# A change to a kernel

A Trainium2 kernel in Tile. Each change is traced through the code before it is run; then its result is given, and at the end why.

## The inputs

From the reference program:

~~~python
kernel_name = 'mk_cond_seq_d1_seqx_r2_a43de0'
~~~

The reference program's inputs, by name, type and shape:

~~~text
x: float32 [16, 512, 512]
cond_1024: float32 [16, 512]
mask_BxSxSx11_ik0: int32 [16, 512, 512, 11]
L0_cond_W_self: float32 [512, 1024]
L0_cond_b_self: float32 [512]
L0_cond_w_bias: float32 [11]
L0_cond_b_bias: float32 []
L0_cond_Wq: float32 [2, 512, 512]
L0_cond_bq: float32 [2, 512]
L0_cond_Wk: float32 [2, 512, 512]
L0_cond_bk: float32 [2, 512]
L0_cond_Wout: float32 [2, 16, 32, 512]
L0_cond_bout: float32 [2, 512]
~~~

## The kernel

This version passes the check below. Parts that the changes do not touch are left out, as marked.

~~~python
from contextlib import ExitStack
import concourse.bass as bass
import concourse.tile as tile
from concourse import mybir
from concourse._compat import with_exitstack
F32 = mybir.dt.float32
I32 = mybir.dt.int32
AF = mybir.ActivationFunctionType
ALU = mybir.AluOpType
AX = mybir.AxisListType
P = 128
NEG = -9000000000000000.0
# ... lines 13 to 33 left out
):
    nc = tc.nc
    B, F, N = xT.shape
    NG, L = adj.shape[3], adj.shape[4]
    H, DH = 16, 32
    C = F // P
    HL = P // DH
    NT = N // P
    BM = B * NG
    S = 2 * NG
    W = H * S
    ND = NG - 1
    WD = H * 2 * ND
    R = P // HL
    HN = (N - NG) // 2
    SCALE = float(1.0 / DH**0.5)
    PSUM = bass.MemoryType.PSUM
    DRAM = bass.MemoryType.DRAM
    const = ctx.enter_context(tc.tile_pool(name="const", bufs=1))
    dram = ctx.enter_context(tc.tile_pool(name="dram", bufs=1, space=DRAM))
    late = ctx.enter_context(tc.tile_pool(name="late", bufs=1))
    load = ctx.enter_context(tc.tile_pool(name="load", bufs=2))
    sfp = ctx.enter_context(tc.tile_pool(name="sfp", bufs=3))
# ... lines 57 to 64 stand in the diff
    qw = const.tile([P, C, B], F32, name="qw")
    qwD = const.tile([P, 2, B], F32, name="qwD")
    wb_sb = const.tile([P, L], F32, name="wb_sb")
    bb_sb = const.tile([P, 1], F32, name="bb_sb")
    kvn = const.tile([P, C, BM], F32, name="kvn")
    near = [const.tile([P, C, WD], F32, tag=f"g{i}", name=f"g{i}") for i in range(2)]
    own = const.tile([P, HL - 1, 2], F32, name="own")
    cq_d = dram.tile([B, H, 2, NG], F32, name="cq_d")
    EARLY = 5
    parts_of = ((0, EARLY), (EARLY, B))
    vw_d = [dram.tile([2, C, (hi - lo) * NG, P], F32, name=f"vw_d{lo}") for lo, hi in parts_of]
    bd_d = [dram.tile([C, hi - lo, 32, HL + 1, DH], F32, name=f"bd_d{lo}") for lo, hi in parts_of]
    g_d = dram.tile([C * C, P, B - 2, WD // C], F32, name="g_d")
    nz_d = dram.tile([B, N], F32, name="nz_d")
    xs, xns, rss, adjs, nzs, sfs, cqs, gs, vds, ves = [{} for _ in range(10)]
    adds, fulls, wts, outs, held, conds, prods = {}, {}, {}, [], [None] * 3, {}, {}
    sums, parts, done = {}, {}, {}
    ksums, fsums, terms, weighs, smalls, cqD, nzD, outsum, outt, whole = [{} for _ in range(10)]
    def behind(one, other):
        if other is not None:
            info = mybir.DependencyInfo(mybir.DependencyClass.Sync, mybir.DependencyReason.DATA)
            tc.add_manual_dep(one.ins, other.ins.name, info, reason="loads in turn")
    def load_x(b, ks=range(C), ins=None):
        if ks[0] == 0:
            if b % 4 == 3:
                t = late.tile([P, B, HL, 2, ND], F32, tag="st", name=f"x{b}").rearrange("p b h d m -> p (b h d m)")
                xs[b] = t[:, : C * N].rearrange("p (c n) -> p c n", c=C)
            else:
                xs[b] = load.tile([P, C, N], F32, tag=f"x{b % 4}", name=f"x{b}", bufs=1)
        at = slice(ks[0], ks[-1] + 1)
        behind(nc.sync.dma_start(xs[b][:, at], xT[b].rearrange("(c p) n -> p c n", p=P)[:, at]), ins)
    def load_xn(b, h, ins=None, js=slice(0, 2)):
        if js.start == 0:
            xns[b, h] = load.tile([P, 2, F], F32, tag="xn", name=f"xn{b}_{h}")
        rows = xn[b].rearrange("(p h j) f -> p h j f", h=2, j=2)[:, h]
        behind(nc.sync.dma_start(xns[b, h][:, js], rows[:, js]), ins)
    def load_adj(b, h, ins=None, ts=slice(0, 2)):
        if ts.start == 0:
            adjs[b, h] = load.tile([P, 2, S * L], I32, tag="adj", name=f"adj{b}_{h}", bufs=3)
        a = adj[b, h * 2 * P : (h + 1) * 2 * P].rearrange("(t p) d m l -> p t (d m l)", p=P)
        behind(nc.sync.dma_start(adjs[b, h][:, ts], a[:, ts]), ins)
    def load_cq(b, ins=None):
        cqs[b] = load.tile([P, 2, HL, S], F32, tag="cq", name=f"cq{b}")
        for p in range(2):
            behind(nc.sync.dma_start(
                cqs[b][bass.ts(p, P // 2)].rearrange("p c h m -> p (c h m)"),
                cq_d[b : b + 1, bass.ts(p, H // 2)].rearrange("b h d m -> b (h d m)").partition_broadcast(P // 2),
            ), ins if p == 0 else None)
    def load_keys(b, ks=range(C), ins=None):
        if ks[0] == 0:
            gs[b] = const.tile([P, C, WD], F32, tag=f"g{b % 2}", name=f"g{b}", bufs=1)
        src = g_d[:, :, b - 2]
        at = slice(C * ks[0], C * (ks[-1] + 1))
        to = gs[b].rearrange("p c (a w) -> p (c a) w", a=C)[:, at]
        behind(nc.sync.dma_start(to, src.rearrange("x p w -> p x w")[:, at]), ins)
    def load_values(b, ins=None, home=None):
        pool, tag = home or (gp, "vd")
        vds[b] = pool.tile([P, 2, HL + 1, DH], F32, tag=tag, name=f"vd{b}", bufs=1)
        for a in range(HL):
            of = bd_d[b >= EARLY][a // 2 * 2 : a // 2 * 2 + 2, b if b < EARLY else b - EARLY]
            behind(nc.sync.dma_start(
                vds[b][bass.ts(a, R)].rearrange("p c j g -> p c (j g)"), of.rearrange("c r j g -> r c (j g)")
# ... lines 127 to 137 left out
    def apart(b, home=None):
        pool, tag = home or (gp, "ve")
        ves[b] = pool.tile([P, 2, HL - 1, 2, DH], F32, tag=tag, name=f"ve{b}", bufs=1)
        for c in range(2):
            nc.gpsimd.tensor_mul(
                ves[b][:, c], vds[b][:, c, 1:HL].unsqueeze(2).to_broadcast([P, HL - 1, 2, DH]),
                own.unsqueeze(3).to_broadcast([P, HL - 1, 2, DH]),
            )
    def blocks(n):
# ... lines 147 to 149 left out
        for e in range(HL):
            for i in range(2):
                j = (e * S) // 32 + i
                for d in range(2):
                    lo = max(e * S + d * NG, 32 * j)
                    hi = min(e * S + (d + 1) * NG, 32 * j + 32)
                    if lo < hi:
                        m, r = lo - e * S - d * NG, lo - 32 * j
                        found.append((bb[:, r : r + hi - lo, j], vv[d, :, m : m + hi - lo, e]))
        return found
    def spill(n, queue=nc.sync):
        for _ in range(n):
            queue.dma_start(*copies.pop(0))
# ... lines 163 to 170 left out
    def store_nz(b):
        nc.sync.dma_start(nz_d[b].rearrange("(p j) -> p j", j=4), rss.pop((b, "flag")))
    def load_nz(b, ins=None):
        nzs[b] = load.tile([P, N], F32, tag="nz", name=f"nz{b}")
        behind(nc.sync.dma_start(nzs[b], nz_d[b : b + 1].partition_broadcast(P)), ins)
    def row_sums(b):
        t = rss[b] = load.tile([P, 2, F], F32, tag="xn", name=f"rx{b}")[:, 0]
        nc.gpsimd.tensor_add(t, xs[b][:, 0], xs[b][:, 1])
# ... lines 179 to 185 stand in the diff
        nc.vector.tensor_scalar(nzs[b], ps[:, :N], 0.0, None, ALU.not_equal)
    def weight_sums():
        (a11, a12), (a21, a22) = [[ws_v[:, 2 * j : 2 * j + 2, bass.ts(i, F // 2)] for j in range(2)] for i in range(2)]
        s1, s2, s3, s4 = (ws_s[:, i] for i in range(4))
        nc.gpsimd.tensor_add(s1, a21, a22)
# ... lines 191 to 193 left out
    def half(l):
        return slice(NG + l * HN, NG + (l + 1) * HN)
    def x_block(b, j, l):
        return xs[b][:, 2 * j : 2 * j + 2, half(l)]
    def x_sum(b, n):
        if b > 0:
            t = xsum.tile([P, 2, HN], F32, tag=f"t{n}", name=f"t{b}_{n}")
        else:
            if n == 1:
                held[0] = sfp.tile([P, C, N], F32, tag="sf", name="t0")
            t = held[0][:, n - 1, : 2 * HN].rearrange("p (k n) -> p k n", k=2)
        sums[b, n] = t
        one, two = {
# ... lines 207 to 211 left out
        done["xsum"] = nc.gpsimd.tensor_sub(t, one, two)
    def product(b, n):
# ... lines 214 to 218 left out
            5: (0, lambda: sums[b, 1]),
            6: (1, lambda: sums[b, 2]),
            7: (2, lambda: sums[b, 3]),
        }[n]
        x = x()
# ... lines 224 to 230 stand in the diff
                    at = i * P + a * P // 2
                    if isinstance(w, tuple):
                        lhs = ws_v[:, 2 * w[1] + k, bass.ds(w[0] * F // 2 + at, P // 2)]
                    else:
                        lhs = ws_s[:, w, k, bass.ds(at, P // 2)]
                    to = parts[b, home][bass.ts(a, P // 2)]
                    nc.tensor.matmul(
                        to[:, bass.ts(i, HN)], lhs, x[:, k], start=first and i + k == 0,
                        stop=last and i + k == 2, skip_group_check=True,
                    )
                    if last and i + k == 2:
                        nc.tensor.matmul(
                            to[:, 2 * HN :], lhs, x[:, k, : 512 - 2 * HN], start=False, stop=True, skip_group_check=True
                        )
    def partial(b, f, l):
        to = block(b, f, l)
        for i in range(2):
            done["partial"] = nc.vector.scalar_tensor_tensor(
                to[:, i], nzs[b][:, half(l)], qw[:, 2 * f + i, b : b + 1], parts[b, "a"][:, bass.ts(i, HN)],
                ALU.mult, ALU.add,
            )
    def block(b, f, l):
        return sfs[b][:, 2 * f : 2 * f + 2, half(l)]
    def joined(b, key, f, l):
        done["joined"] = nc.vector.tensor_add(
            block(b, f, l), parts[b, key][:, : 2 * HN].rearrange("p (i n) -> p i n", i=2), block(b, f, l)
# ... lines 257 to 260 left out
    def mask_mul(b, h, labels=range(11)):
        a = adjs[b, h].rearrange("p t (m l) -> p (t m) l", l=L)
        if labels[0] == 0:
            prods[b, h] = (msk if h == 0 or b == 0 else xsum).tile(
                [P, 2 * S, L + 1], F32, tag="prod", name=f"prod{b}_{h}", bufs=1
# ... lines 266 to 273 left out
    def mask_count(b, h):
        a = adjs[b, h]
        cond = msk.tile([P, 2 * S], F32, tag="cond", name=f"cond{b}_{h}")
        done["count"] = nc.vector.tensor_reduce(cond, a.rearrange("p t (m l) -> p (t m) l", l=L), AX.X, ALU.add)
        nc.gpsimd.tensor_scalar(prods[b, h][:, :, L], cond, 0.0, NEG, ALU.is_le, ALU.mult)
    def mask_sum(b, h):
        add = conds[b, h] = msk.tile([P, 2 * S], F32, tag="add", name=f"add{b}_{h}")
        done["masks"] = nc.vector.tensor_reduce(add, prods.pop((b, h)), AX.X, ALU.add)
        adds[b, h] = msk.tile([P, HL, S], F32, tag=f"both{h}", name=f"both{b}_{h}")
    def mask_spread(b, h, quarters=range(4)):
        add = conds[b, h]
        for a in quarters:
            p, u = bass.ts(a // 2, P // 2), a % 2
            done["spread"] = nc.scalar.copy(
                adds[b, h][p].rearrange("p (t u) m -> p t u m", u=2)[:, :, u],
                add[bass.ts(u, P // 2)].rearrange("p (t m) -> p t m", t=2),
            )
# ... lines 291 to 294 left out
    def key_sum(b, n, engine=nc.gpsimd):
# ... lines 296 to 298 left out
        elif n < 3:
            ksums[b, n] = xsum.tile([P, 2, 2, WD // HL], F32, tag=f"k{n}", name=f"k{b}_{n}")
        to, one, two = {
# ... lines 302 to 306 left out
        done["ksum"] = engine.tensor_sub(to, one, two)
    def feat_sum(b, n, engine=nc.gpsimd):
        if n < 4:
            fsums[b, n] = xsum.tile([P, 2, N // 2], F32, tag=f"f{n}", name=f"f{b}_{n}")
# ... lines 311 to 313 left out
        to, one, two = {
# ... lines 315 to 318 left out
        done["fsum"] = engine.tensor_sub(to, one, two)
    def pair(name, n):
        return ps_s.tile([P, HL, N // 2], F32, tag=f"s{n % 2}", name=name, bufs=1)
    def wide(t):
        return t[:, :, : HL * S]
    def score_terms(slot, of, keys, ks, first=0, groups=range(4)):
        for g in groups:
            for k in ks:
                for p in range(2):
                    nc.tensor.matmul(
                        slot(g)[bass.ts(p, P // 2), : HL * S].rearrange("p (h m) -> p h m", m=NG)[:, :, 1:],
                        of(k)[:, bass.ds(first + g * P // 2, P // 2)],
                        keys(k, p).rearrange("p (h m) -> p h m", m=ND),
                        start=False, stop=k == ks[-1], skip_group_check=True,
                    )
    def score_product(b, n):
        of, keys, to = {
# ... lines 336 to 343 left out
        score_terms(lambda g: terms[b, to][:, g], lambda k: of[:, k], lambda k, q: keys[:, k, q], range(2))
# ... lines 345 to 348 left out
    def split(t):
        return t.rearrange("p g (h m) -> p g h m", m=S)
# ... lines 351 to 353 left out
    def seed_d(b):
        terms[b, "d"] = pair(f"ps_d{b}", b + 1)
        nc.scalar.activation(split(wide(terms[b, "d"])), by_node(b, 0), AF.Copy)
    def seed_c(b):
        terms[b, "c"] = accs.tile([P, HL, N // 2], F32, tag="c", name=f"ps_c{b}")
        nc.scalar.activation(wide(terms[b, "c"]), cqD[b].unsqueeze(1).to_broadcast([P, HL, HL * S]), AF.Copy)
    def full_block(b, c, l):
        t = (msk, xsum)[c].tile([P, 2 * S, L + 1], F32, tag="prod", name=f"full{b}_{c}{l}", bufs=1)
        t = whole[c, l] = t.rearrange("p m l -> p (m l)")[:, : HL * HL * S].rearrange("p (g w) -> p g w", g=HL)
        nc.gpsimd.tensor_add(split(t), cqs[b][:, c].unsqueeze(1).to_broadcast([P, HL, HL, S]), by_node(b, l))
    def seed_block(b, c, l, tiles):
        terms[c, l] = tiles
        n = HL // len(tiles)
        for i, t in enumerate(tiles):
# ... lines 368 to 374 left out
    def weigh_plain(b, c, l, i=0):
# ... lines 376 to 380 left out
        mx = soft.tile([P, n, per // HL], F32, tag="mx", name=f"mx{b}_{c}{l}{i}")
        nc.vector.tensor_reduce(mx, f, AX.X, ALU.max)
        at = weighs[b, c, l][:, bass.ts(i, n)]
# ... lines 384 to 387 left out
    def total_part(b, c, l, i):
        f = weighs[b, c, l][:, bass.ts(i, 2)].rearrange("p g (h m) -> p (g h) m", m=NG)
        sm = soft.tile([P, per // 2], F32, tag="sm", name=f"sm{b}_{c}{l}{i}")
        smalls[i] = terms[c, l][i][:, 0, bass.ds(HL * S, per // 2)] if i else sm
        nc.vector.tensor_reduce(sm, f, AX.X, ALU.add)
        nc.vector.reciprocal(smalls[i], sm)
    def normal_part(b, c, l, i, engine):
        f = weighs[b, c, l][:, bass.ts(i, 2)].rearrange("p g (h m) -> p (g h) m", m=NG)
        engine.tensor_mul(f, f, smalls.pop(i).unsqueeze(2).to_broadcast([P, per // 2, NG]))
# ... lines 397 to 400 left out
    def key_bias(b):
        cqD[b] = msk.tile([P, HL * S], F32, tag="cqD", name=f"cqD{b}", bufs=1)
        c0, c1 = (cqs[b][:, c].rearrange("p h m -> p (h m)") for c in range(2))
        nc.gpsimd.tensor_sub(cqD[b], c1, c0)
    def new_block(b, c, l):
        t = weighs[b, c, l] = soft.tile([P, HL, HL * S], F32, tag="w", name=f"w{b}_{c}{l}", bufs=4)
        return t
    def taken(b, c, l, ins=None):
        behind(nc.scalar.activation(new_block(b, c, l), wide(terms[b, "a"]), AF.Copy), ins)
    def masked(b, c, l):
        t = split(weighs[b, c, l])
        done["masked"] = nc.gpsimd.tensor_add(t, t, by_node(b, l))
    def lowered(b, c, l):
        done["lowered"] = nc.vector.tensor_add(
            split(new_block(b, c, l)), split(wide(terms[b, "a"])), by_node(b, l)
        )
    def joined_with(b, key, c, l):
        t = weighs[b, c, l]
        done["mixed"] = nc.vector.tensor_add(t, wide(terms[b, key]), t)
    def heads(t):
        return t.rearrange("p g (h m) -> p (g h) m", m=NG)
    per = HL * H // 2
    def weigh(b, c, l, engine=None):
        f = heads(weighs[b, c, l])
        if engine is None:
            mx = terms[b + (c < l), "d"][:, 2 * c + l, bass.ds(HL * S, per)]
        else:
            mx = soft.tile([P, per], F32, tag="mx", name=f"mx{b}_{c}{l}")
# ... lines 429 to 433 left out
    def total(b, c, l):
        sm = smalls[b, c, l] = soft.tile([P, per], F32, tag="sm", name=f"sm{b}_{c}{l}")
        nc.vector.tensor_reduce(sm, heads(weighs[b, c, l]), AX.X, ALU.add)
        done["sum"] = nc.vector.reciprocal(sm, sm)
    def normal(b, c, l):
        f = heads(weighs[b, c, l])
        done["normal"] = nc.gpsimd.tensor_mul(
            f, f, smalls.pop((b, c, l)).unsqueeze(2).to_broadcast([P, per, NG])
        )
    def turn(b, c, l):
        if b not in wts:
            wts[b] = work.tile([P, 2, 2, W], F32, tag="wt", name=f"wt{b}")
        done["turn"] = nc.vector.transpose(wts[b][:, c, l], weighs.pop((b, c, l)).rearrange("p g w -> p (g w)"))
    def new_outs(b, homes=None):
        homes = homes or ((accs, "f0"), (accs, "f1"), (accs, "c"))
        tiles = [
            pool.tile([P, 1 + (tag[0] != "f"), 512], F32, tag=tag, name=f"ps_o{b}_{tag}", bufs=1) for pool, tag in homes
# ... lines 451 to 457 left out
    def attend(b, spans=((0, 0, 2 * HL), (1, 0, 2 * HL)), banks=range(HL)):
        ve = ves[b].rearrange("p c j i g -> p c (j i g)")
        pairs, ones = ((1, 2, 1), (5, 2, 3)), ((0, 1, 0), (3, 1, 2), (4, 1, 2), (7, 1, 4))
        runs = (ones, spans[:1]), (pairs, spans), (ones, spans[1:])
        for c, lo, hi, at, n, j in [(*span, *of) for group, those in runs for span in those for of in group]:
            for a in banks:
                r = bass.ts(a, R)
                nc.tensor.matmul(
                    outsum[b][a][bass.ds(at // 2 * DH, n * DH), bass.ds(c * N // 2 + lo * R, (hi - lo) * R)].rearrange(
                        "p (n r) -> p n r", r=R
                    ),
                    ve[r, c, bass.ds((at - 1) * DH, n * DH)] if 0 < j < HL else vds[b][r, c, j],
                    wts[b][r, c].rearrange("p l (g w) -> p (l g) w", g=HL)[:, lo:hi, bass.ts(j, 32)],
                    start=False, stop=n == 1 + (c == 0), skip_group_check=True,
# ... lines 472 to 474 left out
    def finish(b, a):
        if b not in outt:
            outt[b] = work.tile([P, C, N], F32, tag="o", name=f"o{b}", bufs=1)
# ... lines 478 to 481 left out
    def relieve(b, a):
        if b not in outt:
            outt[b] = work.tile([P, C, N], F32, tag="o", name=f"o{b}", bufs=1)
        to = spread_out(outt[b], a)
        nc.scalar.activation(to, outsum[b][a].rearrange("p (c n r) -> p c n r", c=2, r=R), AF.Relu)
    def residual(b, a):
        to = spread_out(outt[b], a)
        nc.gpsimd.tensor_add(to, to, spread_out(xs[b], a))
    def end(b, p, c, engine, us=slice(0, 2)):
        to, of = (
            t[:, 2 * p + c].rearrange("p (n u r) -> p u n r", u=2, r=R)[:, us] for t in (outt[b], xs[b])
        )
        ps = ends[b][p][:, us, bass.ts(c, N // 2)].rearrange("p u (n r) -> p u n r", r=R)
        if engine is nc.vector:
            for u in range(us.stop - us.start):
                nc.vector.scalar_tensor_tensor(to[:, u], ps[:, u], 0.0, of[:, u], ALU.max, ALU.add)
        elif engine is nc.scalar:
            nc.scalar.activation(to, ps, AF.Relu)
        else:
            engine.tensor_add(to, to, of)
    def add_rows(b, p, c, engine):
        to = outt[b][:, 2 * p + c]
        engine.tensor_add(to, to, xs[b][:, 2 * p + c])
    def store(b, cs, ins=None):
        for c in cs:
            behind(nc.sync.dma_start(out[b, bass.ts(c, P)], outt[b][:, c]), ins)
    def feed_a(b):
        t, _ = parts[b] = [accs.tile([P, 512], F32, tag=f"f{i}", name=f"ps_f{b}_{i}") for i in range(2)]
        for i in range(2):
            nc.scalar.activation(t[:, bass.ts(i, HN)], nzs[b][:, half(0)], AF.Copy, scale=qw[:, 2 + i, b : b + 1])
    def feed_d(b):
        for i in range(2):
            nc.scalar.activation(
                parts[b][1][:, bass.ts(i, HN)], nzs[b][:, half(0)], AF.Copy, scale=qwD[:, i, b : b + 1]
            )
    def flag_difference(b):
        nzD[b] = xsum.tile([P, HN], F32, tag="nzD", name=f"nzD{b}")
        nc.gpsimd.tensor_sub(nzD[b], nzs[b][:, half(1)], nzs[b][:, half(0)])
    def feed_c(b):
        for i in range(2):
            nc.scalar.activation(parts[b][1][:, bass.ts(i, HN)], nzD[b], AF.Copy, scale=qw[:, 2 + i, b : b + 1])
    def feed(b, j):
        return parts[b][j][:, : 2 * HN].rearrange("p (i n) -> p i n", i=2)
    def self_product(b, n):
# ... lines 526 to 535 left out
        for i in range(2):
            for k in range(2):
                for a in range(2):
                    at = i * P + a * P // 2
                    if isinstance(w, tuple):
                        lhs = ws_v[:, 2 * w[1] + k, bass.ds(w[0] * F // 2 + at, P // 2)]
                    else:
                        lhs = ws_s[:, w, k, bass.ds(at, P // 2)]
                    nc.tensor.matmul(
                        parts[b][n in (2, 3, 5)][bass.ts(a, P // 2), bass.ts(i, HN)], lhs, x[:, k],
                        start=False, stop=k == 1, skip_group_check=True,
                    )
    def self_sum(b, n):
        if n < 4:
            sums[b, n] = xsum.tile([P, 2, HN], F32, tag=f"t{n}", name=f"t{b}_{n}")
        to, one, two = {
# ... lines 552 to 556 left out
        done["xsum"] = nc.gpsimd.tensor_sub(to, one, two)
    def self_copy(b, f, l):
        done["copied"] = nc.scalar.activation(block(b, f, l), feed(b, 0), AF.Copy)
    def self_join(b, f, l):
        done["joined"] = nc.vector.tensor_add(block(b, f, l), feed(b, 1), block(b, f, l))
    def self_lift(b):
        for i in range(2):
            done["lift"] = nc.vector.scalar_tensor_tensor(
# ... lines 565 to 571 stand in the diff
        kvT = sp.tile([P, C, BM], F32, name="kvT")
        q_sb = sp.tile([P, C, B], F32, name="q_sb")
        sel = sp.tile([P, B], F32, name="sel")
        bs_sb = sp.tile([P, C], F32, name="bs_sb")
        bk_sb = sp.tile([P, 2, C], F32, name="bk_sb")
        bq_sb = sp.tile([P, 2, C], F32, name="bq_sb")
        bqw = sp.tile([P, 2, C], F32, name="bqw")
        bqbd = sp.tile([P, 2, C, DH], F32, name="bqbd")
        ones = sp.tile([P, P], F32, name="ones")
        br_sb = sp.tile([P, F], F32, name="br_sb")
        ws_q = load.tile([P, C, F], F32, tag="x2", name="ws_q", bufs=1)
        wk_sb = [sfp.tile([P, C, F], F32, tag="sf", name=f"wk{d}") for d in range(2)]
        kvD = sfp.tile([P, C, N], F32, tag="sf", name="kvD")[:, :, : B * ND]
        with tc.tile_pool(name="setup_k", bufs=1) as sk:
# ... lines 586 to 589 left out
            ps_q = ps_s.tile([P, 2, 512], F32, tag="s0", name="ps_q4", bufs=1)
            for a in range(HL):
                nc.vector.memset(ps_q[:, 0, bass.ts(a, F // HL)], 0.0)
            for c in range(C):
                nc.vector.memset(bqbd[:, :, c], 0.0)
            nc.gpsimd.memset(sel, 0.0)
            for k in range(C):
                nc.gpsimd.affine_select(
# ... lines 598 to 604 stand in the diff
                queue.dma_start(sb, src.rearrange("(c p) f -> p c f", p=P))
            def kv_rows(k):
                rows(xkv[:, k : k + 1], xkvT[bass.ts(k, P)])
            def weight_rows(k, queue):
                rows(ws_v[:, k : k + 1], wsT[bass.ts(k, P)], queue)
            for k in range(C - 1):
# ... lines 611 to 622 left out
            for d in range(2):
                rows(wq_sb[:, d], wq[d])
            nc.sync.dma_start(br_sb, b_row.partition_broadcast(P))
            load_x(0)
            nc.sync.dma_start(wb_sb, w_bias.partition_broadcast(P))
            load_adj(0, 0)
            nc.sync.dma_start(bq_sb, bq)
            nc.sync.dma_start(bb_sb, b_bias.partition_broadcast(P))
# ... lines 631 to 642 stand in the diff
                        kv_ps[fc][bass.ts(a, w), :BM], ws_v[:, k, bass.ds(fc * P + a * w, w)], xkv[:, k],
                        start=(k == 0), stop=(k == C - 1),
                    )
            for k in range(C - 1):
                for fc in range(C - (k == C - 2)):
                    kv_terms(fc, k, 2 * R)
            for k in range(C):
                nc.tensor.matmul(
                    ps_q[bass.ds(k * DH, B), 0], q_sb[:, k], ws_q[:, k], start=True, stop=True
                )
            ps_n = ps_s.tile([P, 2, 512], F32, tag="s1", name="ps_nk", bufs=1)[:, 0]
# ... lines 654 to 659 left out
            for c in range(C):
                for a in range(HL):
                    nc.tensor.matmul(
                        ps_q[bass.ts(a, R), 1, bass.ts(c, B)], q4[:, bass.ds(c * P + a * R, R)], sel, start=True, stop=True
                    )
            ps_w = ps_q[:, 1, : C * B].rearrange("p (c b) -> p c b", b=B)
            nc.scalar.copy(qw, ps_w)
            for fc, k in ((1, 3), (2, 3), (3, 2), (3, 3)):
                kv_terms(fc, k)
            for fc in range(C):
                qp = sk.tile([P, B, NG], F32, tag="qp", name=f"qp{fc}", bufs=4)
                engine = nc.gpsimd if fc else nc.vector
                engine.tensor_mul(
                    qp, nzk.rearrange("p (b m) -> p b m", m=NG),
                    (qw if fc else ps_w)[:, fc].unsqueeze(2).to_broadcast([P, B, NG]),
                )
                nc.vector.tensor_add(
                    kvn[:, fc], kv_ps[fc][:, :BM], qp.rearrange("p b m -> p (b m)")
# ... lines 678 to 684 stand in the diff
            nc.vector.tensor_sub(qwD, qw[:, :2], qw[:, 2:])
            weight_sums()
            row_sums(0)
# ... lines 688 to 694 stand in the diff
                        nc.tensor.matmul(
                            ps[bass.ts(a, R), : B * ND], wk_sb[d][:, k, bass.ds(jc * P + a * R, R)], kvD[:, k],
                            start=(k == 0), stop=(k == C - 1),
                        )
                if len(ks) == C:
                    key_end(d, jc)
            def key_end(d, jc):
                by = bk_sb[:, d, jc : jc + 1]
                nc.vector.tensor_scalar(khD[:, d * C + jc], of[d, jc][:, : B * ND], by, by, ALU.add, ALU.subtract)
            early = ps_s.tile([P, 2, 512], F32, tag="s0", name="ps_k", bufs=1)
            of = {(d, 0): early[:, d] for d in range(2)}
            def bias_terms(d, c):
                t = msk.tile([P, H * S], F32, tag="full", name=f"bqt{d}{c}")[:, :F]
                nc.vector.scalar_tensor_tensor(
                    t, wq_sb[:, d, c], 1.0, br_sb, ALU.mult, ALU.mult, accum_out=bqw[:, d, c : c + 1],
                )
            def biases():
                nc.vector.tensor_add(bqw, bqw, bq_sb)
                for hl in range(HL):
                    nc.scalar.activation(
                        bqbd[bass.ts(hl, DH), :, :, hl], bqw[bass.ts(hl, DH)], AF.Copy, scale=SCALE
# ... lines 716 to 722 stand in the diff
                        start=True, stop=True,
                    )
# ... lines 725 to 731 stand in the diff
                    nc.gpsimd.dma_start(
                        cq_d[:, bass.ts(c, HL), d].rearrange("b h m -> h b m"),
                        t[c * DH : c * DH + HL].rearrange("p (b m) -> p b m", m=NG),
                    )
            ended = []
# ... lines 737 to 743 stand in the diff
                        nc.tensor.matmul(
                            ps[bass.ds(i * rows + a * R, R)], kvT[:, k, bass.ds(t * P + a * R, R)], wo_sb[d][:, k],
                            start=(k == 0), stop=(k == C - 1),
                        )
                if k == C - 1:
                    ended.append((t, ds, ps))
            def value_pieces():
                while ended:
                    t, ds, ps = ended.pop()
                    rows = min(P, BM - t * P)
                    if (t, ds) == (1, (1,)):
                        v = load.tile([P, 2, S * L], F32, tag="adj", name="v11", bufs=3).rearrange("p t w -> p (t w)")[:, :F]
                    else:
                        v = msk.tile([P, H * S], F32, tag="full", name=f"v{t}{ds[0]}")[:, :F]
                    nc.vector.scalar_tensor_tensor(v, br_sb, 0.5, ps, ALU.mult, ALU.add)
                    for i, d in enumerate(ds):
                        edge = EARLY * NG
                        for n, lo, hi in ((0, 0, edge), (1, edge, rows)) if t == 0 else ((1, 0, rows),):
                            nc.gpsimd.dma_start(
                                vw_d[n][d, :, bass.ds(t * P + lo - n * edge, hi - lo)].rearrange("c r w -> r c w"),
                                v[bass.ds(i * rows + lo, hi - lo)].rearrange("p (c w) -> p c w", c=C),
# ... lines 765 to 804 stand in the diff
                            )
                        nc.sync.dma_start(g_d[C * fc + hg], st[:, 2:].rearrange("p b h d m -> p b (h d m)"))
            def block_product(n):
                product(0, n)
                f, args = {
# ... lines 810 to 813 left out
                f(*args)
            steps = {
                "b": [(biases, ())],
                "c": [(bias_scores, (d,)) for d in range(2)],
                "m": [(bias_terms, (d, c)) for c in range(C) for d in range(2)],
                "n": [(row_flags, (b,)) for b in range(2)],
                "p": [(block_product, (n,)) for n in (1, 2, 6, 7, 5, 4, 3)],
# ... lines 821 to 840 stand in the diff
                        key_rows(*rest[r], (k,))
                if C - 1 in ks:
# ... lines 843 to 905 stand in the diff
                    load_cq(1)
    accs = ctx.enter_context(tc.tile_pool(name="ps_loop", bufs=1, space=PSUM))
    soft = ctx.enter_context(tc.tile_pool(name="soft", bufs=2))
    gp = ctx.enter_context(tc.tile_pool(name="gp", bufs=1))
    xsum = ctx.enter_context(tc.tile_pool(name="xsum", bufs=1))
    work = ctx.enter_context(tc.tile_pool(name="work", bufs=2))
    with tc.manual_schedule():
# ... lines 913 to 916 left out
        for b in range(B - 1):
            one, two, more, further = b > 0, b > 1, b + 1 < B, b + 2 < B
            def at(yes, f, *args):
                if yes:
                    f(*args)
            score_product(b, 1)
            key_sum(b, 2)
            at(one, weigh, b - 1, 0, 1)
# ... lines 925 to 927 left out
            elif more:
# ... lines 929 to 940 left out
            if more:
# ... lines 942 to 944 left out
            if more:
                feed_d(b + 1)
                self_sum(b + 1, 2)
            at(one, key_bias, b)
            at(more, flag_difference, b + 1)
            score_product(b, 2)
            at(one, expo, b - 1, 0, 1)
# ... lines 952 to 960 left out
            if more:
                at(one, mask_mul, b + 1, 0, range(0, 4))
# ... lines 963 to 967 left out
            if more:
                at(one, load_keys, b + 1, range(1, 2), done["weigh"])
# ... lines 970 to 973 left out
                at(one, mask_mul, b + 1, 0, range(4, 7))
            at(b == 1, self_join, b + 1, 0, 0)
            if one:
# ... lines 977 to 981 left out
            if more:
# ... lines 983 to 986 left out
                mask_mul(b + 1, 0, range(7 if one else 0, 11))
            if b != 1:
                total(b, 0, 0)
                at(one and more, load_keys, b + 1, range(2, 3), done["sum"])
# ... lines 991 to 999 left out
            at(one and more, load_keys, b + 1, range(3, 4), done["sum" if b == 1 else "lowered"])
            at(two, turn, b - 1, 0, 1)
            at(two and more, load_cq, b + 1, done.get("turn"))
            at(two, apart, b - 1)
            if more:
                self_product(b + 1, 6)
                self_lift(b + 1)
                at(further, load_x, b + 2, range(1), done["lift"])
                mask_count(b + 1, 0)
            if b == 1:
                turn(0, 0, 1)
                load_cq(2, done["turn"])
            at(further, load_x, b + 2, range(1, 2), done["count"])
            turn(b, 0, 0)
            at(further, load_x, b + 2, range(2, 3), done["turn"])
# ... lines 1015 to 1021 left out
            if more:
                mask_sum(b + 1, 0)
                at(further, load_x, b + 2, range(3, 4), done["masks"])
# ... lines 1025 to 1031 left out
            at(0 < b < B - 3, load_xn, b + 3, 0, done["mixed"], slice(0, 1))
            at(0 < b and further, store_nz, b + 2)
            weigh(b, 1, 1)
            at(0 < b < B - 3, load_xn, b + 3, 0, done["weigh"], slice(1, 2))
            if more:
# ... lines 1037 to 1044 left out
            at(more, mask_mul, b + 1, 1, range(6, 11))
# ... lines 1046 to 1049 left out
            if more:
                at(b == 1, apart, 0)
                at(b != 1 and further, key_sum, b + 1, 1)
                mask_spread(b + 1, 0)
                mask_count(b + 1, 1)
                at(0 < b < B - 3, load_xn, b + 3, 1, done["count"], slice(0, 1))
                self_join(b + 1, 1, 1)
                at(0 < b < B - 3, load_xn, b + 3, 1, done["joined"], slice(1, 2))
# ... lines 1058 to 1066 left out
            at(further, load_adj, b + 2, 0, done["mixed"], slice(0, 1 + (b == 0)))
            weigh(b, 1, 0)
            at(one, new_outs, b - 1)
            at(one, seed_out, b - 1, 2)
            at(one, seed_out, b - 1, 3)
            expo(b, 1, 0)
            def rounds(b):
                turn(b, 1, 1)
                at(further, load_adj, b + 2, 0, done["turn"], slice(1, 2))
                if one:
                    if more:
# ... lines 1078 to 1142 left out
        load_values(b, home=(xsum, "k1"))
# ... lines 1144 to 1209 left out
def kernel(**inputs):
# ... lines 1211 to 1217 left out
    B, N, F = x.shape
    NG = 20
# ... lines 1220 to 1240 left out
    arrays, args = {}, []
    for name, a in host.items():
        a = np.ascontiguousarray(a)
        arrays[f"in_{name}"] = a
        args.append(nc.dram_tensor(f"in_{name}", a.shape, mybir.dt.from_np(a.dtype), kind="ExternalInput").ap())
    args.append(nc.dram_tensor("out_T", (B, F, N), F32, kind="ExternalOutput").ap())
# ... lines 1247 to 1250 left out
~~~

## The check

Each version is built for the chip and then run in the instruction-level simulator with its race detector on. The run must end, and the outputs must be finite and agree with the reference within bounds. A version can fail by a data race, a semaphore race, a deadlock, NaN or inf, wrong values, a read of memory that it has not written, or a refusal by the build. The simulator fills memory that was never written with NaN and refuses most reads of bytes that still belong to an earlier tile. Tile gives a tile its slot at its first write; tiles of one tag take their slots in the order in which the code first writes them, while other ready work may be reordered; a deadlock over slots is found when the kernel is built.

## Change 1, to the kernel above

~~~diff
--- before.py
+++ after.py
@@ -57,8 +57,8 @@
     msk = ctx.enter_context(tc.tile_pool(name="msk", bufs=2))
     ps_s = ctx.enter_context(tc.tile_pool(name="ps_s", bufs=2, space=PSUM))
     acc = {}
-    def bank(name):
-        return acc["pool"].tile([P, 512], F32, tag="acc", name=name)
+    def bank(name, i):
+        return acc["pool"].tile([P, 512], F32, tag=f"acc{i}", name=name)
     ctx.enter_context(tc.manual_schedule())
     ws_v = const.tile([P, C, F], F32, name="ws_v")
     ws_s = const.tile([P, 4, 2, F // 2], F32, name="ws_s")
@@ -179,7 +179,7 @@
         for k in range(2, C):
             nc.gpsimd.tensor_add(t, t, xs[b][:, k])
     def row_flags(b):
-        ps = bank(f"ps_nz{b}")
+        ps = bank(f"ps_nz{b}", 1)
         for a in range(HL):
             nc.tensor.matmul(ps[bass.ts(a, R), :N], ones[:, :R], rss[b], start=True, stop=True)
         nzs[b] = load.tile([P, N], F32, tag="nz", name=f"nz{b}")
@@ -224,7 +224,7 @@
         home = "d" if n == 2 else "c" if n in (3, 5) else "a"
         first, last = n in (1, 2, 5), n in (2, 3, 4)
         if first:
-            parts[b, home] = bank(f"ps_{home}{b}")
+            parts[b, home] = bank(f"ps_{home}{b}", int(home == "a"))
         for i in range(2):
             for k in range(2):
                 for a in range(2):
@@ -565,7 +565,7 @@
                 block(b, 0, 1)[:, i], nzs[b][:, half(1)], qwD[:, i, b : b + 1],
                 parts[b][0][:, bass.ts(i, HN)], ALU.mult, ALU.add,
             )
-    with tc.tile_pool(name="setup", bufs=1) as sp, tc.tile_pool(name="ps_acc", bufs=4, space=PSUM) as acc["pool"]:
+    with tc.tile_pool(name="setup", bufs=1) as sp, tc.tile_pool(name="ps_acc", bufs=1, space=PSUM) as acc["pool"]:
         wq_sb = sp.tile([P, 2, C, F], F32, name="wq_sb")
         wo_sb = [sp.tile([P, C, F], F32, name="wo0")]
         khD = sp.tile([P, 2 * C, B * ND], F32, name="khD")
@@ -598,7 +598,8 @@
                     out=sel, in_=sel, pattern=[[-1, B]], compare_op=ALU.not_equal, fill=1.0,
                     base=-k * DH, channel_multiplier=1,
                 )
-            warm = bank("ps_warm")
+            extra = acc["pool"].tile([P, 2, 512], F32, tag="t2", name="ps_kv")
+            warm = extra[:, 1]
             for _ in range(6):
                 nc.tensor.matmul(warm[:, :P], ones, ones, start=True, stop=True)
             def rows(sb, src, queue=nc.sync):
@@ -631,12 +632,10 @@
             wo_sb.append(load.tile([P, C, F], F32, tag="x2", name="wo1", bufs=1))
             for d in range(2):
                 rows(wo_sb[d], woT[d])
-            load_x(1)
-            load_adj(0, 1)
             nc.gpsimd.tensor_add(rsk, xkv[:, 0], xkv[:, 1])
             for k in range(2, C):
                 nc.gpsimd.tensor_add(rsk, rsk, xkv[:, k])
-            kv_ps = [bank(f"ps_kv{fc}") for fc in range(C)]
+            kv_ps = [*(bank(f"ps_kv{fc}", fc) for fc in range(2)), extra[:, 0], extra[:, 1]]
             def kv_terms(fc, k, w=R):
                 for a in range(P // w):
                     nc.tensor.matmul(
@@ -678,7 +677,7 @@
                 )
                 each = kvn[:, fc].rearrange("p (b m) -> p b m", m=NG)
                 nc.vector.tensor_sub(
-                    kvD[:, fc].rearrange("p (b m) -> p b m", m=ND), each[:, :, 1:],
+                    kvD[:, fc].rearrange("p (m b) -> p b m", b=B), each[:, :, 1:],
                     each[:, :, :1].to_broadcast([P, B, ND]),
                 )
                 nc.scalar.activation(kvT[:, fc], kvn[:, fc], AF.Identity, bias=bs_sb[:, fc : fc + 1])
@@ -688,7 +687,7 @@
             own_rows()
             def key_rows(d, jc, ks=range(C)):
                 if ks[0] == 0 and (d, jc) not in of:
-                    of[d, jc] = bank(f"ps_k{d}{jc}")
+                    of[d, jc] = bank(f"ps_k{d}{jc}", d)
                 ps = of[d, jc]
                 for k in ks:
                     for a in range(HL):
@@ -716,7 +715,7 @@
                     )
         with tc.tile_pool(name="setup_g", bufs=3) as sg:
             def bias_scores(d):
-                ps = bank(f"ps_c{d}")
+                ps = bank(f"ps_c{d}", 1)
                 for c in range(C):
                     nc.tensor.matmul(
                         ps[bass.ts(c, DH), : B * ND], bqbd[:, d, c], khD[:, d * C + c],
@@ -725,7 +724,7 @@
                 t = stages["c"][:, d, :BM]
                 nc.scalar.copy(
                     t.rearrange("p (b m) -> p b m", m=NG)[:, :, 1:],
-                    ps[:, : B * ND].rearrange("p (b m) -> p b m", m=ND),
+                    ps[:, : B * ND].rearrange("p (m b) -> p b m", b=B),
                 )
                 nc.gpsimd.tensor_add(t, t, bb_sb.to_broadcast([P, BM]))
                 for c in range(C):
@@ -737,7 +736,7 @@
             def values(t, ds, k):
                 rows = min(P, BM - t * P)
                 if k == 0:
-                    held[1 + t // 2] = bank(f"ps_v{t}{ds[0]}")
+                    held[1 + t // 2] = bank(f"ps_v{t}{ds[0]}", int((t, ds) == (0, (1,))))
                 ps = held[1 + t // 2]
                 for i, d in enumerate(ds):
                     for a in range(rows // R):
@@ -765,40 +764,35 @@
                             )
             stages = {"c": load.tile([P, 2, F], F32, tag="xn", name="c")}
             nc.gpsimd.memset(stages["c"][:, :, :BM], 0.0)
-            def keys(runs):
-                pairs = [ps_s.tile([P, 2, 512], F32, tag=f"s{i}", name=f"ps_g{runs[0]}{i}", bufs=1) for i in range(2)]
-                at = 0
-                for fc, hg, d, lo, hi in runs:
-                    n = (hi - lo) * ND
-                    for hl in range(HL):
-                        r = bass.ts(hl, DH)
-                        nc.tensor.matmul(
-                            pairs[hl // 2][:, hl % 2, at : at + n], wq_sb[r, d, hg, bass.ts(fc, P)],
-                            khD[r, d * C + hg, lo * ND : hi * ND], start=at == 0, stop=True, skip_group_check=True,
-                        )
-                    at += n
-                if not units and runs is bursts[-1]:
-                    for hl in range(HL):
-                        r = bass.ts(hl, DH)
-                        nc.tensor.matmul(
-                            pairs[hl // 2][:, hl % 2, at:], wq_sb[r, 0, 0, :P], khD[r, 0, : 512 - at],
-                            start=False, stop=True, skip_group_check=True,
-                        )
-                at = 0
-                for fc, hg, d, lo, hi in runs:
-                    n = (hi - lo) * ND
+            def keys(n):
+                runs = bursts[n]
+                pairs = [ps_s.tile([P, 2, 512], F32, tag=f"s{i}", name=f"ps_g{n}{i}", bufs=1) for i in range(2)]
+                both = acc["pool"].tile([P, 2, 512], F32, tag="t2", name=f"ps_g{n}2") if n + 1 < len(bursts) else None
+                each = [sorted(runs, key=lambda run: hl % 2 == (run[5] > 0)) for hl in range(HL)]
+                gone = [0] * HL
+                while any(each):
+                    hl = min((hl for hl in range(HL) if each[hl]), key=lambda hl: gone[hl])
+                    fc, hg, d, lo, hi, more, at = each[hl].pop(0)
+                    r, w = bass.ts(hl, DH), (hi - lo) * B
+                    gone[hl] += w
+                    to = both[:, hl // 2, bass.ds(hl % 2 * 256 + at, w)] if more else pairs[hl // 2][:, hl % 2, bass.ds(at, w)]
+                    nc.tensor.matmul(
+                        to, wq_sb[r, d, hg, bass.ts(fc, P)], khD[r, d * C + hg, lo * B : hi * B],
+                        start=at == 0 and not (more and hl % 2), stop=True, skip_group_check=True,
+                    )
+                for fc, hg, d, lo, hi, more, at in runs:
                     if (fc, hg) not in stages:
                         stages[fc, hg] = (late if hg == C - 1 else sg).tile([P, B, HL, 2, ND], F32, tag="st", name=f"st{fc}{hg}")
                     st = stages[fc, hg]
                     for half in range(2):
-                        to = st[:, lo:hi, bass.ts(half, 2), d].rearrange("p b h m -> p h b m")
-                        of = pairs[half][:, :, at : at + n].rearrange("p h (b m) -> p h b m", m=ND)
+                        to = st[:, :, bass.ts(half, 2), d, lo:hi].rearrange("p b h m -> p h m b")
+                        of = both[:, half].rearrange("p (h w) -> p h w", h=2) if more else pairs[half]
+                        of = of[:, :, bass.ds(at, (hi - lo) * B)].rearrange("p h (m b) -> p h m b", b=B)
                         if half == 0:
                             nc.scalar.activation(to, of, AF.Copy, scale=SCALE)
                         else:
                             nc.vector.tensor_scalar(to, of, SCALE, None, ALU.mult)
-                    at += n
-                    if d == 1 and hi == B:
+                    if d == 1 and hi == ND:
                         for b in range(2):
                             nc.gpsimd.tensor_copy(
                                 near[b][:, fc, bass.ts(hg, WD // C)], st[:, b].rearrange("p h d m -> p (h d m)")
@@ -821,20 +815,18 @@
                 "v": [(values, (t, (d,), k)) for t in range(2) for d in range(2) for k in range(C)],
                 "w": [(values, (2, (0, 1), k)) for k in range(C)],
             }
-            plan = "mmvv bvv vvc vvc vvn vvw vw vw wn p p p p p p p".split()
-            units = [(fc, hg, d, b) for fc in range(C) for hg in range(C) for d in range(2) for b in range(B)]
+            plan = "mm mmm mmmvvv vvv vvvb cvvv vvc vvn wwwn wp pp pp pp".split()
+            units = [(fc, hg, d, m) for fc in range(C) for hg in range(C) for d in range(2) for m in range(ND)]
             bursts = []
-            while units:
-                runs = []
-                for fc, hg, d, b in units[: 25 + (len(bursts) % 5 < 3)]:
-                    if runs and runs[-1][:3] == (fc, hg, d):
-                        runs[-1] = (*runs[-1][:4], b + 1)
+            for lo in range(0, len(units), 48):
+                bursts.append([])
+                for i, (fc, hg, d, m) in enumerate(units[lo : lo + 48]):
+                    more, at = i // 32, i % 32 * B
+                    if at and bursts[-1][-1][:3] == (fc, hg, d):
+                        bursts[-1][-1][4] = m + 1
                     else:
-                        runs.append((fc, hg, d, b, b + 1))
-                del units[: 25 + (len(bursts) % 5 < 3)]
-                bursts.append(runs)
+                        bursts[-1].append([fc, hg, d, m, m + 1, more, at])
             rest = [(d, hg) for hg in range(C) for d in range(2)]
-            first = None
             for rs, ks in (((0, 2), (0, 1)), ((1, 3), (0, 1)), ((0, 1), (2, 3)), ((2, 3), (2, 3))):
                 for k in ks:
                     for r in rs:
@@ -843,63 +835,57 @@
                     for r in rs:
                         key_end(*rest[r])
             del rest[:4]
-            for n, runs in enumerate(bursts):
-                for i in range(len(rest)):
-                    if (i < 1 and n > 0) or any(fc == 0 and (d, hg) == rest[0] for fc, hg, d, _, _ in runs):
-                        key_rows(*rest.pop(0))
-                if n in (3, 4):
-                    values(*steps["v"].pop(0)[1])
+            for n in range(len(bursts)):
                 if n == 0:
                     bo_rows = [load.tile([P, N], F32, tag="nz", name=f"bo{d}") for d in range(2)]
                     for d in range(2):
                         nc.sync.dma_start(bo_rows[d], bout[d : d + 1].partition_broadcast(P))
-                keys(runs)
-                if n == 8:
+                keys(n)
+                if n == 1:
+                    load_x(1)
+                if n == 2:
+                    load_adj(0, 1)
+                if n == 5:
                     mask_count(0, 0)
-                if n == 14:
+                if n == 9:
                     mask_count(0, 1)
-                if n == 17:
+                if n == 11:
                     mask_sum(0, 1)
-                value_pieces()
-                if rest:
-                    for kind in "mm" if n else ():
-                        f, args = steps[kind].pop(0)
-                        f(*args)
-                    continue
-                if n == 7:
+                if n < 2:
+                    for _ in range(2):
+                        key_rows(*rest.pop(0))
+                if n == 4:
                     mask_mul(0, 0)
-                first = n if first is None else first
-                for kind in plan[n - first] if n - first < len(plan) else ():
+                for kind in plan[n]:
                     f, args = steps[kind].pop(0)
                     f(*args)
                     if kind == "w":
                         value_pieces()
-                if n == first:
+                value_pieces()
+                if n == 2:
                     for d in range(2):
                         nc.gpsimd.tensor_add(br_sb, br_sb, bo_rows[d])
-                if n > first:
-                    value_pieces()
-                if n == 10:
-                    mask_sum(0, 0)
-                    load_cq(0)
-                if n == 9:
+                if n == 5:
                     row_sums(1)
                     copies = blocks(0)
-                if n > 13:
+                if n == 6:
+                    mask_sum(0, 0)
+                if 5 < n < 12:
                     spill(1, nc.gpsimd)
                     spill(1)
-                if n == 11:
+                if n == 7:
+                    load_cq(0)
                     mask_mul(0, 1)
                     new_self(0)
                     for i in range(1, 5):
                         x_sum(0, i)
-                if 10 < n < 15:
-                    mask_spread(0, 0, (n - 11,))
-                if n == 16:
+                if 6 < n < 9:
+                    mask_spread(0, 0, (2 * n - 14, 2 * n - 13))
+                if n == 10:
                     gs.update(enumerate(near))
                     key_sum(0, 1)
                     load_adj(1, 0)
-                if n == 18:
+                if n == 11:
                     mask_spread(0, 1)
                     key_bias(0)
                     load_adj(1, 1)
~~~

### Trace

1. The hunks, in order.
- `bank` takes `i`; tag `acc` becomes `acc0` or `acc1`.
- `row_flags` uses `acc1`.
- `product`: home "a" uses `acc1`; "c" and "d" use `acc0`.
- `ps_acc` goes from 4 bufs to 1.
- New tile `extra` [P,2,512], tag `t2`; `warm` is `extra[:, 1]`.
- `load_x(1)` and `load_adj(0, 1)` move into the burst loop; `kv_ps` is acc0, acc1, `extra[:, 0]`, `extra[:, 1]`.
- `kvD` columns become (m b).
- `key_rows` uses `acc{d}`.
- `bias_scores` uses `acc1` and reads (m b).
- `values` uses `acc1` for (0,(1,)), otherwise `acc0`.
- `keys(n)` is rewritten with a third tile `both` (tag `t2`); the padding matmuls go.
- New `plan`, 48-unit bursts, new positions of the side steps.

2. Constants. The old version consumes 16 v, 4 w and 8 m, so C=4 and F=512; HL = P // DH = 4. The test `rows = min(P, BM - t * P)` with two `ds` in 128 partitions at t=2 gives rows 64, BM=320, B=16. ND=19, so B*ND=304. PSUM: `ps_s` s0 and s1 take 2 banks each; acc0, acc1 and t2 take 1+1+2. The total is 8 banks, which fits.

3. Plan counts. Units are 4·4·2·19=608, so there are 13 bursts and the last has 32 units. The plan has 13 words. Counts are m 2+3+3=8; v 3+3+3+3+2+2=16; b 1; c 2; n 2; w 3+1=4; p 1+2+2+2=7. Every list is emptied exactly. Burst 12 has i<32, so `more`=0 and `both=None` is never used.

4. Layout. Both `kvD` and `khD` hold column m·16+b. `khD[..., lo * B : hi * B]` selects an m range, and the copy reads `p h (m b) -> p h m b` into `st[..., d, lo:hi]` as `p h m b`. `bias_scores` reads `(m b)` as well. Main runs end at 32·16=512 columns, one bank. Extra runs end at 16·16=256, half a bank. At i=32 `at` is 0, so a new run starts there. The indices agree.

5. Key rows before use. Four pairs (hg 0,1) are finished before the loop. Burst 0 covers units 0–47 (hg ≤1), and burst 1 covers 48–95, reaching hg 2 at unit 76. `key_rows` after burst 0 pops (0,2) and (1,2). Burst 2 covers 96–143 and reaches hg 3 at 114, and those rows follow burst 1. Each `khD` block is written before its read.

6. Slots with one buffer per tag. acc0 runs kv0, then k01 (if `rest[2]` = (0,1) is not `early`), k02, k03, v00, v10 (t=1,d=0), v11, v20, d0, c0. acc1 runs kv1, k11, k12, k13, v01, c0, c1, nz0, nz1, a0.
- v order: n=2 v00 k0–2; n=3 v00 k3, v01 k0–1; n=4 v01 k2–3, v10 k0. v00 is freed by `value_pieces()` at the end of n=3, before v10.
- n=5 opens with c on acc1; v01 was drained at the end of n=4. v10 ends within n=5, and v11 starts at n=6 after the drain.
- v11 ends at n=7 and is drained before w at n=8. `held[2]` on acc0 coexists with n and p1 on acc1.
- p order 1,2,6,7,5,4,3: p2 takes d on acc0 at n=10, after w drained at n=9; p5 takes c on acc0 at n=11. The release of d depends on the table in lines 810–813, which is left out.
No cycle shows in the printed lines.

7. Written bits in `both`. Is hl=1's first extra run safe with `start=False`? It overwrites only if hl=0's `start=True` has already cleared the bank's bits. The sort key `hl % 2 == (run[5] > 0)` puts extra runs first for odd hl: for hl=1 the key is False when more=0, so main runs come first. For hl=0 the key is True when more=0, so extra runs come first. This corrects the opening clause: even hl begins with extra runs. With `gone` all 0, hl=0 issues its at=0 extra run with start first, and hl=1 reaches the bank later, at columns 256 and up. The Trainium skill, "PSUM — Partial Sum Buffer", states that a first matmul clears the whole bank's bits and later ones overwrite where the bit is clear. The values are therefore right.

8. Row tiles in one bank. `r = bass.ts(hl, DH)` places `wq_sb[r]` and `khD[r]` at partitions 32·hl, so each hl is a different row tile. In the old code each hl owned its bank, `pairs[hl // 2][:, hl % 2]`. Now `both[:, hl // 2, bass.ds(hl % 2 * 256 + at, w)]` puts hl=0 and hl=1 into bank 0 of `both`, and hl=2 and hl=3 into bank 1, on all 128 output partitions.

Burst 0 has runs A (d0, m0–19, w=304), B (d1, 0–13, at 304, w=208), C (extra, d1, 13–19, w=96) and D (extra, hg1 d0, 0–10, at 96, w=160). The issue order is:
- h0C (96), h1A (304), h2C, h3A
- h0D (256), h2D, h0A (560), h2A
- h1B (512), h3B, h1C, h3C
- then h0B, h2B, h1D, h3D

h0D and h1C write the same bank from different row tiles, five matmuls apart.

9. What orders h0D and h1C? The same PSUM page states that different row tiles cannot access one bank at the same time and that software must synchronise them. It also says that colliding writes raise error 1004. Between two TensorE instructions Tile gives queue order only. The Trainium skill, "TensorE: Matmul & The Clock Gate", says matmuls start and end in program order, but row tiles overlap with starts about 4 ns apart. h0A, on row tile 0, lies between h0D and h1C. The code has no wait or manual dependency there, so the separation rests on issue spacing within the array pipeline rather than on a completion signal. The sort is an attempt at spacing, not a guard.

10. Remaining places.
- `warm` and `kv_ps[3]` share a bank, and `kv_terms` starts with `start=(k == 0)` using full 128-row operands.
- `extra[:, 0]` columns past BM are never read.
- With the padding removed, all 512 main columns are written in each burst, and `both` is filled to 256 per half.
- `br_sb += bo_rows` at n=2 follows the last m in program order and precedes the first `value_pieces` read at n=3.
- `load_cq(0)` at n=7 follows both c steps (n=5, 6).
- `row_sums(1)` at n=5 follows `load_x(1)` at n=1.
- `mask_mul(0, 1)` at n=7 follows `load_adj(0, 1)` at n=2.
- `spill` copies 12 entries from n=6, possibly reading `vw_d[0]`, which v00 and v01 wrote by n=4. The source lines 147–149 are left out.
- `key_sum(0, 1)` at n=10 reads `near` while fc=3 is still being written up to burst 12. The slices it reads (lines 302–306) are left out.

11. Weighing. Space, counts, slots, layout and written bits close. The riskiest new access is the shared bank of `both`. In the traced order, the same-row-tile matmul h0A cannot stream before h0D finishes, and h1B does the same on tile 1 before h1C, so the two writers are kept well apart by the line `sorted(runs, key=...)` together with in-order matmuls. A collision is possible only if that spacing is not counted as an order. The forecast is a narrow pass, with a PSUM bank conflict as the leading alternative.

Verdict before the run: it passes the check (chance of passing: 57 in 100).

### Result

The version failed with a data race.

~~~text
PsumBankConflict: PSUM bank conflict (core 0): PE WRITE(ps_g02_375) and the earlier PE WRITE(ps_g02_375) both use PSUM bank 4, partitions 0-31, and nothing orders them: the earlier instruction is PE instruction #197 and engine PE is only synchronized with PE instructions through #132. PSUM collision: two Tensor Engine matmuls from different row tiles (stationary operands at SBUF partitions 0 and 32, tiling mode 32x128) write the same PSUM bank quadrant (partitions 0-127 and 0-127) without ordering. The PE array runs different row tiles of one tiling mode concurrently; on trn2 this is NRT error 1004 (PSUM_COLLISION) at 4 or more fp32 columns per matmul and silently wrong sums at 1-2 columns.
Prior Instruction I-436 :  PE Matmult out=[dt.float32@ps_g02_375_set+240:[[1024, 128], [1, 16]]] in=[dt.float32@khD_102_set+448:[[2432, 32], [1, 16]], dt.float32@wq_sb_100_set+512:[[4096, 32], [1, 128]]] start_tensor_calc=False stop_tensor_calc=True tile_size=(32, 128) tile_position=(0, 0) 
Current Instruction I-505 :  PE Matmult out=[dt.float32@ps_g02_375_set+256:[[1024, 128], [1, 16]]] in=[dt.float32@khD_102_set+79248:[[2432, 32], [1, 16]], dt.float32@wq_sb_100_set+133120:[[4096, 32], [1, 128]]] start_tensor_calc=False stop_tensor_calc=True tile_size=(32, 128) tile_position=(32, 0) 
~~~

## Trying a fix

Steps 8 and 9 found it: bank 4 of `ps_g02_375` takes row tile 0 at column 240, then row tile 32 at 256. Each bank needs one `hl`, so extras alternate between head pairs. Widths of 16 show the list-to-tuple merge test always failing; it is mended.

~~~diff
--- before.py
+++ after.py
@@ -769,29 +769,28 @@
                 pairs = [ps_s.tile([P, 2, 512], F32, tag=f"s{i}", name=f"ps_g{n}{i}", bufs=1) for i in range(2)]
                 both = acc["pool"].tile([P, 2, 512], F32, tag="t2", name=f"ps_g{n}2") if n + 1 < len(bursts) else None
-                each = [sorted(runs, key=lambda run: hl % 2 == (run[5] > 0)) for hl in range(HL)]
+                each = [[run for run in runs if run[7] == hl // 2] for hl in range(HL)]
                 gone = [0] * HL
                 while any(each):
                     hl = min((hl for hl in range(HL) if each[hl]), key=lambda hl: gone[hl])
-                    fc, hg, d, lo, hi, more, at = each[hl].pop(0)
+                    fc, hg, d, lo, hi, more, at, _ = each[hl].pop(0)
                     r, w = bass.ts(hl, DH), (hi - lo) * B
                     gone[hl] += w
-                    to = both[:, hl // 2, bass.ds(hl % 2 * 256 + at, w)] if more else pairs[hl // 2][:, hl % 2, bass.ds(at, w)]
+                    to = (both if more else pairs[hl // 2])[:, hl % 2, bass.ds(at, w)]
                     nc.tensor.matmul(
                         to, wq_sb[r, d, hg, bass.ts(fc, P)], khD[r, d * C + hg, lo * B : hi * B],
-                        start=at == 0 and not (more and hl % 2), stop=True, skip_group_check=True,
+                        start=at == 0, stop=True, skip_group_check=True,
                     )
-                for fc, hg, d, lo, hi, more, at in runs:
+                for fc, hg, d, lo, hi, more, at, half in runs:
                     if (fc, hg) not in stages:
                         stages[fc, hg] = (late if hg == C - 1 else sg).tile([P, B, HL, 2, ND], F32, tag="st", name=f"st{fc}{hg}")
                     st = stages[fc, hg]
-                    for half in range(2):
-                        to = st[:, :, bass.ts(half, 2), d, lo:hi].rearrange("p b h m -> p h m b")
-                        of = both[:, half].rearrange("p (h w) -> p h w", h=2) if more else pairs[half]
-                        of = of[:, :, bass.ds(at, (hi - lo) * B)].rearrange("p h (m b) -> p h m b", b=B)
-                        if half == 0:
-                            nc.scalar.activation(to, of, AF.Copy, scale=SCALE)
-                        else:
-                            nc.vector.tensor_scalar(to, of, SCALE, None, ALU.mult)
-                    if d == 1 and hi == ND:
+                    to = st[:, :, bass.ts(half, 2), d, lo:hi].rearrange("p b h m -> p h m b")
+                    of = both if more else pairs[half]
+                    of = of[:, :, bass.ds(at, (hi - lo) * B)].rearrange("p h (m b) -> p h m b", b=B)
+                    if half == 0:
+                        nc.scalar.activation(to, of, AF.Copy, scale=SCALE)
+                    else:
+                        nc.vector.tensor_scalar(to, of, SCALE, None, ALU.mult)
+                    if half == 1 and d == 1 and hi == ND:
                         for b in range(2):
                             nc.gpsimd.tensor_copy(
@@ -819,12 +818,16 @@
             units = [(fc, hg, d, m) for fc in range(C) for hg in range(C) for d in range(2) for m in range(ND)]
             bursts = []
-            for lo in range(0, len(units), 48):
+            gone = [0, 0]
+            while gone[1] < len(units):
                 bursts.append([])
-                for i, (fc, hg, d, m) in enumerate(units[lo : lo + 48]):
-                    more, at = i // 32, i % 32 * B
-                    if at and bursts[-1][-1][:3] == (fc, hg, d):
-                        bursts[-1][-1][4] = m + 1
-                    else:
-                        bursts[-1].append([fc, hg, d, m, m + 1, more, at])
+                for pr in range(2):
+                    lo = gone[pr]
+                    gone[pr] = lo + (64 if len(bursts) % 2 == 1 - pr else 32)
+                    for i, (fc, hg, d, m) in enumerate(units[lo : gone[pr]]):
+                        more, at = i // 32, i % 32 * B
+                        if at and bursts[-1][-1][:3] == [fc, hg, d]:
+                            bursts[-1][-1][4] = m + 1
+                        else:
+                            bursts[-1].append([fc, hg, d, m, m + 1, more, at, pr])
             rest = [(d, hg) for hg in range(C) for d in range(2)]
             for rs, ks in (((0, 2), (0, 1)), ((1, 3), (0, 1)), ((0, 1), (2, 3)), ((2, 3), (2, 3))):
~~~

Every bank now has one row tile per burst. Pairs take 64 and 32 units alternately, so 608 units still need 13 bursts, and the last extra tile fills both banks to 512 columns. Pair 1 never leads, so its final run safely closes a stage; a span of 64 units touches at most three stages, and key rows remain early enough. No PSUM is added. The main risk is a later fault, behind the first, in the moved side steps or single-buffer tags. Chance of passing: 77 in 100.

The patched version passed the check.

The run confirms that one row tile per bank of `both` clears the conflict; the patched version was not run on a chip. This cures the fault and adds no wait. It keeps the third tile and the 13 bursts, but gives up equal 48-unit shares: in bursts 0 to 11 one pair takes 64 units and the other 32, so pair 1 lags pair 0 by 32 units after each of the bursts 0, 2, 4, 6, 8 and 10. In burst 12 both pairs take the last 32 units. The merge change was not tested alone. The printed lines show no other place to mend.

## Why change 1 failed

The rule is that two row tiles of one tiling mode may write one PSUM bank quadrant only with an order between them that software supplies. The Trainium skill, "PSUM — Partial Sum Buffer", states it, and Tile adds only queue order between two TensorE accesses to one tile. Before the change `pairs[hl // 2][:, hl % 2]` gave each `hl` a bank of its own.

Writes of this width that overlap raise error 1004 on a chip. Whether writes 69 instructions apart overlap is not run and not settled.

The trace in hindsight. Step 9 found the fault: "The code has no wait or manual dependency there". Step 11 then dismissed it: "h0A cannot stream before h0D finishes ... so the two writers are kept well apart". The tensor page gives program order of starts and of ends, which does not make a later matmul on another row tile start after an earlier one ends. Between different row tiles of one tiling mode that write one bank quadrant the check wants an order that a wait or an explicit drain supplies. The pair stands in burst 0 of the printed code with none, so step 9 already implied a failure.

Step 8 names the row tiles and the shared bank rightly, but its runs and issue order are false. Its widths 304, 208, 96 and 160 and "five matmuls apart" assumed that runs merge. `append([fc, hg, d, m, m + 1, more, at])` stores a list, and its slice never equals the tuple `(fc, hg, d)`. Every run is 16 wide, and 68 matmuls lie between the pair. No second fault showed once the patched version gave each bank one row tile.

To carry over. When a change packs the outputs of matmuls whose operands start at different 32-partition row tiles of one tiling mode into one PSUM bank quadrant, look for a wait on the earlier matmul's completion or an explicit drain before the other row tile writes there, or give each row tile its own bank. Sorting or spacing in the TensorE queue is not such a wait.
